# A change to a kernel

A Trainium2 kernel in raw Bass for eight cores. Each change is traced through the code before it is run; then its result is given, and at the end why.

## The inputs

From the reference program:

~~~python
kernel_name = 'mk_seq_preln_d1_jaxref_r8_b2f98b'
_drawn_inputs = setup_inputs
def setup_inputs(seed: int=0):
    np.random.seed(seed)
    _w = jnp.asarray
    def _L0_attn_setup():
        import jax, jax.numpy as jnp
        import numpy as np
        N_HEADS = 32
        ROPE_THETA = 10000.0
        def _rope_cos_sin(sl, head_dim, dtype):
            inv_freq = 1.0 / ROPE_THETA ** (jnp.arange(0, head_dim, 2, dtype=jnp.float32) / head_dim)
            pos = jnp.arange(sl, dtype=jnp.float32)
            freqs = pos[:, None] * inv_freq[None, :]
            emb = jnp.concatenate([freqs, freqs], axis=-1)
            return (jnp.cos(emb).astype(dtype), jnp.sin(emb).astype(dtype))
        def _rotate_half(x):
            h = x.shape[-1] // 2
            return jnp.concatenate([-x[..., h:], x[..., :h]], axis=-1)
        key = jax.random.key(seed)
        ks = jax.random.split(key, 5)
        bs, sl, hs = (2, 256, 512)
        scale = hs ** (-0.5)
        return {'hidden_states': jax.random.normal(ks[0], (bs, sl, hs), jnp.float32), 'wq': jax.random.normal(ks[1], (hs, hs), jnp.float32) * scale, 'wk': jax.random.normal(ks[2], (hs, hs), jnp.float32) * scale, 'wv': jax.random.normal(ks[3], (hs, hs), jnp.float32) * scale, 'wo': jax.random.normal(ks[4], (hs, hs), jnp.float32) * scale}
    _L0_attn_in = _L0_attn_setup()
    def _L0_ffn_setup():
        import jax, jax.numpy as jnp
        import numpy as np
        import math
        B, S, IN, OUT = (4, 256, 512, 512)
        E, R, K = (8, 64, 128)
        SCALE = 64.0 / 64.0
        MULTIPLIER = 1.0
        key = jax.random.key(seed)
        ks = jax.random.split(key, 6)
        return {'x': jax.random.normal(ks[0], (B, S, IN), jnp.float32), 'W_org': jax.random.normal(ks[1], (OUT, IN), jnp.float32) * 0.02, 'lora_down': jax.random.normal(ks[2], (E, IN, R), jnp.float32) * 0.02, 'lora_up': jax.random.normal(ks[3], (E, R, OUT), jnp.float32) * 0.02, 'lora_keys': jax.random.normal(ks[4], (E, K), jnp.float32), 'Wq': jax.random.normal(ks[5], (K, IN), jnp.float32) * 0.02}
    _L0_ffn_in = _L0_ffn_setup()
    _d = {'L0_attn_hidden_states': _L0_attn_in['hidden_states'], 'L0_attn_wq': _L0_attn_in['wq'], 'L0_attn_wk': _L0_attn_in['wk'], 'L0_attn_wv': _L0_attn_in['wv'], 'L0_attn_wo': _L0_attn_in['wo'], 'L0_ffn_W_org': _L0_ffn_in['W_org'], 'L0_ffn_lora_down': _L0_ffn_in['lora_down'], 'L0_ffn_lora_up': _L0_ffn_in['lora_up'], 'L0_ffn_lora_keys': _L0_ffn_in['lora_keys'], 'L0_ffn_Wq': _L0_ffn_in['Wq']}
    _x0 = _d['L0_attn_hidden_states']
    _d['L0_attn_hidden_states'] = jax.random.normal(jax.random.fold_in(jax.random.key(seed), 1), (2, 1024, 512), dtype=_x0.dtype)
    del _x0
    return _d
def setup_inputs(seed=0):
    import zlib
    import numpy as np
    out = dict(_drawn_inputs(seed))
    spreads = {}
    factors = {'L0_ffn_lora_keys': 23.6, 'L0_ffn_Wq': 27.221}
    for name, (base, spread) in spreads.items():
        noise = np.random.default_rng([zlib.crc32(name.encode()), seed]).standard_normal(out[name].shape)
        drawn = base * np.exp(spread * noise) if base else spread * noise
        out[name] = jnp.asarray(drawn.astype(out[name].dtype))
    for name, factor in factors.items():
        out[name] = (out[name] * factor).astype(out[name].dtype)
    return out
~~~

## The kernel

This version passes the check below. Parts that the changes do not touch are left out, as marked.

~~~python
from contextlib import ExitStack
import concourse.bass as bass
from concourse import mybir
ALU = mybir.AluOpType
ACT = mybir.ActivationFunctionType
AX = mybir.AxisListType
F32 = mybir.dt.float32
F32R = mybir.dt.float32r
BF16 = mybir.dt.bfloat16
P = 128
CORES = 8
HEADS = 32
THETA = 10000.0
EPS = 1e-5
EXPERTS, RANK, KEY = 8, 64, 128
EARLY_BLOCKS = {1: [(0, 0)], 2: [(0, 1)], 3: [(1, 0)], 4: [(1, 1)], 9: [(0, 2)], 10: [(1, 2)], 11: [(2, 0), (2, 1)]}
DMA = 16
def wait(eng, sem, value):
    if value > 0:
        eng.wait_ge(sem, value)
class Sizes:
    def __init__(s, seq, dim):
        s.S, s.D = seq, dim
        s.HD = dim // HEADS
        s.HALF = s.HD // 2
        s.DC = dim // P
        s.CT = 512
        s.NC = seq // s.CT
        s.TT = s.CT // P
        s.KT = seq // P
        s.SG = HEADS // 16
# ... lines 32 to 42 stand in the diff
    pe.matmul(out, a_hi, b_lo, start=False, stop=False, **how)
    return pe.matmul(out, a_lo, b_hi, start=False, stop=last, **how)
NEWTON_STEPS = 4
def rsqrt_newton(dve, small, s_step, base, s_sqrt, roots):
# ... lines 47 to 50 left out
    dve.tensor_tensor(t, t, v, ALU.mult).then_inc(s_step, 1)
    dve.wait_ge(s_step, base + 2)
    dve.scalar_tensor_tensor(out=t, in0=t, scalar=0.25, in1=h, op0=ALU.mult, op1=ALU.add).then_inc(s_step, 1)
    dve.wait_ge(s_step, base + 3)
    dve.reciprocal(r, t).then_inc(s_step, 1)
    dve.wait_ge(s_step, base + 4)
# ... lines 57 to 95 stand in the diff
        s.s_neg = sem("neg_steps")
        s.s_rows = [sem(f"neg_rows_loaded{n}") for n in range(z.NC)]
        def tiles(qc):
# ... lines 99 to 116 stand in the diff
            if kind == "turn":
                s.turn_at[g, what] = k
        s.last_tile = {(g, t[0]): k for k, (kind, g, t) in enumerate(s.items) if kind == "tile"}
    def slot(s, g, step):
        lo, hi = s.span[g]
        early = s.LEFT if (g, step) == (0, 0) else 0
        return min(lo + s.SLOTS[step], hi) - early, min(lo + s.SLOTS[step + 1], hi)
    def fill(s, pe, banks, lo, hi):
        z = s.z
        for k in range(lo, hi):
            kind, g, what = s.items[k]
            par, bank = g % 2, banks[k % 3]
# ... lines 129 to 148 stand in the diff
    def take(s, dve, banks, lo, hi):
        z = s.z
        for k in range(lo, hi):
            kind, g, what = s.items[k]
# ... lines 153 to 163 stand in the diff
            else:
                for j in range(heads):
                    scores = bank[:, j * width:(j + 1) * width]
                    ins = dve.tensor_tensor_reduce(out=scores, in0=scores, in1=s.c["causal"][:, z.CT - width:],
                                                   scale=1.0, scalar=-3e38, op0=ALU.add, op1=ALU.max,
                                                   accum_out=to[:, j:j + 1])
                ins.then_inc(s.s_taken, 1)
# ... lines 171 to 183 stand in the diff
        s.all = sb("values", [P, z.NC, z.G, z.TT, z.GH * z.HD], F32)
        s.group = [sb(f"v_group{n}", [P, z.KT, z.GH, 2 * z.HD], F32) for n in range(2)]
        s.s_ones = sem("v_ones_ready")
        s.s_group = sem("v_group_chunk_ready")
    def copy(s, pool, g, chunk):
        z = s.z
# ... lines 190 to 195 stand in the diff
    def __init__(s, nc, z, c, sb, sem):
        s.z, s.c = z, c
        s.LAST = z.G // 2 - 1
        s.raw = sb("out_raw", [P, z.NC, z.CT], F32)
        s.sums = sb("sums", [P, z.GH * z.S // P], F32)
# ... lines 201 to 203 left out
        s.inv_last = sb("last_inverse_sums", [P, z.TT, z.GH], F32)
        s.attn_last = sb("last_attn_turned", [P, z.TT, z.GH, z.HD], F32)
        s.hi = sb("attn_hi", [P, z.DC, z.S], F32R)
        s.lo = sb("attn_lo", [P, z.DC, z.S], F32R)
# ... lines 208 to 218 left out
        s.s_rows = sem("last_attn_turned_back")
# ... lines 220 to 223 left out
    def rows_out(s, sp, g):
        sp.wait_ge(s.s_raw, s.z.NC * (g + 1))
        sp.dma_start(s.bounce[g].rearrange("h r t -> (h r) t"),
                     s.raw[:, :, :].rearrange("p c t -> p (c t)")).then_inc(s.s_bounce, DMA)
    def rows_in(s, sp, g):
        z, half = s.z, 64 * (g % 2)
        sp.wait_ge(s.s_bounce, DMA * (g + 1))
        wait(sp, s.s_back, DMA * g)
        sp.dma_start(s.sums[:, :], s.bounce[g][:, z.HD].rearrange("h (x y) -> h x y", x=P // z.GH)).then_inc(s.s_sums, DMA)
        wait(sp, s.s_div, g // 2)
        sp.dma_start(s.num[half:half + 64, :], s.bounce[g][:, 0:z.HD]).then_inc(s.s_num, DMA)
# ... lines 235 to 240 left out
    def inverse_in(s, sp, g):
        z, half = s.z, 64 * (g % 2)
        sp.wait_ge(s.s_back, DMA * (g + 1))
        one = s.inverse[g:g + 1].rearrange("a h t -> h a t").broadcast_to([z.GH, z.HD, z.S])
# ... lines 245 to 268 left out
    def turn_last(s, pe, chunk, bank):
        z = s.z
        pe.wait_ge(s.s_raw, z.NC * (z.G - 1) + chunk + 1)
        for t in range(z.TT):
            mm = pe.transpose(bank[:, t * P:(t + 1) * P], s.raw[:, chunk, t * P:(t + 1) * P], s.c["ident"][:, :])
        mm.then_inc(s.s_turned, 1)
    def divide_last(s, dve, chunk, bank):
        z = s.z
        rows = bank[:, :].rearrange("p (t h r) -> p t h r", t=z.TT, h=z.GH)
# ... lines 278 to 284 left out
    def turn_back(s, pe, chunk, bank):
        pe.wait_ge(s.s_last, chunk + 1)
        for t in range(s.z.TT):
            mm = pe.matmul(bank[64:, t * P:(t + 1) * P], s.attn_last[:, t].rearrange("p h f -> p (h f)"), s.c["ident"][:, :],
# ... lines 289 to 300 left out
def project_tile(pe, z, c, finish, bank, n, blocks):
    cols = slice(n * P, (n + 1) * P)
    for k in blocks:
        pe.wait_ge(finish.s_lo, k + 1 + (n // z.TT + 1 if k == finish.LAST else 0))
        mm = exact_product(pe, bank, finish.hi[:, k, cols], finish.lo[:, k, cols], c["wo_hi"][:, k], c["wo_lo"][:, k],
                           k == 0, k == finish.LAST, skip_group_check=True)
    return mm
def layer_kernel(nc, z, x, w_in, rope, w_o, w_org, down_t, up, keys_t, wq, out):
    with ExitStack() as keep:
        def sb(name, shape, dt):
            return keep.enter_context(nc.sbuf_tensor(name, shape, dt))
        def sem(name):
            return keep.enter_context(nc.semaphore(name))
        c = {
            "ident": sb("ident", [P, P], F32),
            "ident_b": sb("ident_b", [P, P], BF16),
# ... lines 317 to 321 left out
        stacks = Stacks(nc, z, sb, sem)
        row_max = RowMax(nc, z, c, stacks, sb, sem)
        values = Values(z, sb, sem)
        project_phase(nc, z, c, x, w_in, rope, stacks, row_max, values)
        for name, blocks, width in (("wo", z.DC, z.D), ("down", z.ER, z.D), ("w_org", 1, z.D), ("up", z.ER, P),
                                    ("wq", 1, z.D), ("keys", 1, EXPERTS)):
# ... lines 328 to 333 left out
        singles = [keep.enter_context(nc.psum_tensor(f"bank{n}", [P, z.CT], F32)) for n in range(4, 8)]
        attention_phase(nc, z, c, x, (w_o, down_t, w_org, up, wq, keys_t), stacks, row_max, values, finish, pairs, singles)
        banks = [pair[:, n] for pair in pairs for n in range(2)] + [bank[:, :] for bank in singles]
        ffn_phase(nc, z, c, values, finish, banks, out)
def project_phase(nc, z, c, x, w_in, rope, stacks, row_max, values):
    NU = z.NU
    QKC = 2 * z.D
    with ExitStack() as ctx:
        def sb(name, shape, dt):
# ... lines 343 to 353 stand in the diff
        xlo = sb("xlo", [P, z.NC, z.DC, z.CT], F32R)
# ... lines 355 to 361 stand in the diff
        pt = ctx.enter_context(nc.psum_tensor("pt", [P, 2, z.DC, P], F32))
        pu = ctx.enter_context(nc.psum_tensor("pu", [P, 2, 2, z.CT], F32))
        pv = ctx.enter_context(nc.psum_tensor("pv", [P, z.D], F32))
        spare = ctx.enter_context(nc.psum_tensor("spare_bank", [P, z.CT], F32))
# ... lines 366 to 368 left out
        s_wlo = [sem(f"wlo_ready{n}") for n in range(3)]
# ... lines 370 to 373 left out
        s_xn = sem("xn_ready")
        s_tr = sem("transposed")
        s_xhi = sem("xhi_ready")
        s_xlo = sem("xlo_ready")
        s_unit = sem("unit_projected")
        s_v = sem("v_projected")
# ... lines 380 to 396 stand in the diff
        MAX_CUTS = [lo + (hi - lo) * n // CUTS for n in range(CUTS + 1)]
        block = ctx.enter_context(nc.Block())
        def late_slot(n):
# ... lines 400 to 403 left out
        def _(sp):
            def load_x(i):
                wait(sp, s_xn, z.TT * i)
                for t in range(z.TT):
                    row = i * z.CT + t * P
                    sp.dma_start(xin[:, t, :], x[row:row + P, :]).then_inc(s_x[t], DMA)
            def store_parts(i, p):
# ... lines 411 to 427 stand in the diff
                for k in range(z.DC):
                    sp.dma_start(wraw[k][:, cols], w_in[k * P:(k + 1) * P, cols]).then_inc(s_wraw[n], DMA)
                if n < z.NC:
                    sp.dma_start(table[:, n], rope[n]).then_inc(s_table[n], DMA)
            load_x(1)
            for p in range(NU - 1):
# ... lines 434 to 436 left out
            store_parts(0, NU - 1)
            store_parts(1, 0)
            store_parts(1, 1)
            for g in range(2):
                load_first_stacks(g, 1)
# ... lines 442 to 455 stand in the diff
            return buf[:, i, :, t * P:(t + 1) * P]
        @block.gpsimd
        def _(pool):
            pool.memset(c["ident"][:, :], 0.0).then_inc(s_setup, 1)
            pool.memset(c["ident_b"][:, :], 0.0).then_inc(s_setup, 1)
            pool.memset(c["causal"][:, :], 0.0).then_inc(s_setup, 1)
            pool.wait_ge(s_setup, 3)
            for m in (c["ident"], c["ident_b"]):
                pool.affine_select(out=m[:, :], in_=m[:, :], compare_op=ALU.not_equal, fill=1.0, base=0,
                                   pattern=[[-1, P]], channel_multiplier=1).then_inc(c["s_const"], 1)
            pool.affine_select(out=c["causal"][:, z.CT - P:], in_=c["causal"][:, z.CT - P:], compare_op=ALU.is_ge, fill=-3e38,
                               base=0, pattern=[[-1, P]], channel_multiplier=1).then_inc(c["s_const"], 1)
            def rotate(i):
                for u in range(NU):
# ... lines 470 to 476 stand in the diff
                    pool.tensor_tensor(ro[:, 1], pr[:, 2], pr[:, 3], ALU.add).then_inc(s_rot, 1)
                    if n:
                        rest_of(n - 1)
# ... lines 480 to 507 stand in the diff
        @block.scalar
        def _(act):
# ... lines 510 to 512 left out
            def upper(i, t):
                act.wait_ge(s_tr, z.TT * i + t + 1)
# ... lines 515 to 529 stand in the diff
            def whole_hi(n, blocks=range(z.DC)):
                act.wait_ge(s_wraw[n], DMA * z.DC)
                for k in blocks:
                    act.copy(whi[:, k, SECTIONS[n]], wraw[k][:, SECTIONS[n]]).then_inc(s_whi, 1)
# ... lines 534 to 542 left out
            for i in range(z.NC):
                for p in range(NU):
                    if i == 1 and p:
                        store_v(AFTER_UNIT[p - 1][0])
                    if i == 0 and p in (1, 2):
# ... lines 548 to 557 stand in the diff
                    row_max.load_rows(act, 0, 0)
        @block.vector
        def _(dve):
            def ln_stats(i):
                base = LN_STEPS * i
                for t in range(z.TT):
                    dve.wait_ge(s_x[t], DMA * (i + 1))
                    ins = dve.bn_stats(stats[:, t, :], xin[:, t, :])
# ... lines 566 to 572 left out
            def ln_apply(i):
                rsqrt_newton(dve, [small[:, n] for n in range(4)], s_ln, LN_STEPS * i + 3, s_sqrt, i + 1)
                wait(dve, s_tr, z.TT * i)
                for t in range(z.TT):
                    dve.tensor_scalar(xn[:, t, :], xin[:, t, :], mv[:, t, 0:1], small[:, 3, t:t + 1],
                                      ALU.subtract, ALU.mult).then_inc(s_xn, 1)
            def lower(i, t):
                dve.wait_ge(s_xhi, z.TT * i + t + 1)
                dve.tensor_tensor(x_tile(xlo, i, t), turned(i, t), x_tile(xhi, i, t).bitcast(F32),
                                  ALU.subtract).then_inc(s_xlo, 1)
            def products(i, u, half):
                n = NU * i + u
                a, b = pu[:, u % 2, 0, :], pu[:, u % 2, 1, :]
                if half == 0:
                    dve.wait_ge(s_unit, n + 1)
                    wait(dve, s_rot, 2 * n - 2)
                    dve.tensor_tensor(prod[:, u % 2, 0], a, table[:, i, 0], ALU.mult)
                    dve.tensor_tensor(prod[:, u % 2, 1], b, table[:, i, 1], ALU.mult).then_inc(s_prod, 1)
                else:
                    dve.tensor_tensor(prod[:, u % 2, 2], b, table[:, i, 0], ALU.mult)
                    dve.tensor_tensor(prod[:, u % 2, 3], a, table[:, i, 1], ALU.mult).then_inc(s_prod, 1)
            def units(i, first=0):
                dve.wait_ge(s_table[i], DMA)
                for u in range(first, NU):
# ... lines 597 to 599 left out
                        lower(1, 2 * u - 2)
                        lower(1, 2 * u - 1)
# ... lines 602 to 613 stand in the diff
                lower(0, t)
            ln_stats(1)
            dve.wait_ge(s_table[0], DMA)
# ... lines 617 to 621 left out
            row_max.take(dve, max_banks, MAX_CUTS[0], MAX_CUTS[-1])
        @block.tensor
        def _(pe):
            pe.wait_ge(c["s_const"], 3)
            def transpose(i, t):
                pe.wait_ge(s_xn, z.TT * i + t + 1)
                wait(pe, s_xlo, i * (z.TT + t - 1))
                for k in range(z.DC):
                    mm = pe.transpose(turned(i, t)[:, k, :], xn[:, t, k * P:(k + 1) * P], c["ident"][:, :])
                mm.then_inc(s_tr, 1)
            def first_half_unit(out, col):
# ... lines 633 to 635 left out
                for k in range(z.DC):
                    pe.wait_ge(s_wlo[0], k + 1)
                    pe.matmul(out, wlo[:, k, col], xhi[:, 0, k], start=False, stop=False)
                pe.wait_ge(s_xlo, z.TT)
                for k in range(z.DC):
                    mm = pe.matmul(out, whi[:, k, col], xlo[:, 0, k], start=False, stop=(k == z.DC - 1))
                return mm
            def unit(i, p):
                n, u = NU * i + p, ORDER[i][p]
                wait(pe, s_prod, 2 * n - 2)
                for half in range(2):
                    col = slice(u * 2 * P + half * P, u * 2 * P + (half + 1) * P)
                    if n == 0 and half == 0:
                        mm = first_half_unit(pu[:, 0, 0, :], col)
                        continue
                    for k in range(z.DC):
                        if i == 0 and half == 0 and u % z.SG == 0:
                            pe.wait_ge(s_wlo[u // z.SG], k + 1)
                        mm = exact_product(pe, pu[:, p % 2, half, :], whi[:, k, col], wlo[:, k, col],
                                           xhi[:, i, k], xlo[:, i, k], k == 0, k == z.DC - 1)
                mm.then_inc(s_unit, 1)
            def project_v(n, k):
# ... lines 658 to 664 left out
                mm = exact_product(pe, v_bank(n), x_tile(xhi, i, t)[:, k], x_tile(xlo, i, t)[:, k],
# ... lines 666 to 668 left out
            def fill_maxima(lo, hi):
                for k in range(lo, hi):
                    kind, _, what = row_max.items[k]
# ... lines 672 to 695 left out
def attention_phase(nc, z, c, x, weights, stacks, row_max, values, finish, st, singles):
    STEPS = [(qc, kb) for qc in range(z.NC) for kb in range(z.TT * (qc + 1))]
# ... lines 698 to 702 left out
    def q0(step):
        qc, kb = STEPS[step]
        return max(0, kb - z.TT * qc) * P
    with ExitStack() as ctx:
        def sb(name, shape, dt):
            return ctx.enter_context(nc.sbuf_tensor(name, shape, dt))
        def sem(name):
            return ctx.enter_context(nc.semaphore(name))
        qs, ks = stacks.q, stacks.k
# ... lines 712 to 726 left out
        def evacuate(eng, copy, g, qc):
            eng.wait_ge(s_pv, NS * g + (z.TT if qc == 0 else NS))
            wait(eng, finish.s_bounce, DMA * g)
            copy(finish.raw[:, qc, :], po[:, :]).then_inc(finish.s_raw, 1)
        @block.sync
        def _(sp):
            def load_stacks(g, tc):
                last_reader = NS - 1 if tc else NS - 1 - z.TT
                wait(sp, s_qk, 2 * (NS * (g - 2) + last_reader + 1))
                stacks.load(sp, g, tc)
            def load_residual():
                sp.wait_ge(values.s_group, z.NC * z.G)
                sp.dma_start(values.residual(), x.rearrange("(t p) d -> p t d", p=P)).then_inc(c["s_residual"], DMA)
            for g in range(z.G):
                if 0 < g < z.G - 1:
                    load_stacks(g + 1, 1)
                if g > 0:
                    finish.rows_out(sp, g - 1)
                    finish.rows_in(sp, g - 1)
# ... lines 746 to 752 stand in the diff
                    finish.inverse_out(sp, g - 1)
                    finish.inverse_in(sp, g - 1)
            load_residual()
        @block.gpsimd
        def _(pool):
            def mask(g, step):
                pool.wait_ge(s_exp, 2 * (NS * g + step) + 2)
                t = probs[step % RING][:, :, 0:P]
                pool.affine_select(out=t, in_=t, compare_op=ALU.is_ge, fill=0.0, base=0,
                                   pattern=[[0, z.GH], [1, P]], channel_multiplier=-1).then_inc(s_mask, 1)
            def split_rest(name, k):
                pool.wait_ge(s_hi, pieces.index((name, k)) + 1)
                pool.tensor_tensor(c[name + "_lo"][:, k], c[name][:, k], c[name + "_hi"][:, k].bitcast(F32),
                                   ALU.subtract).then_inc(s_lo, 1)
            for g in range(z.G):
                pair = (g - 3) // 2
                for step in range(NS):
                    if step in MASKED:
                        mask(g, step)
                    if step == 3 and g + 1 < z.G:
                        wait(pool, s_pv, NS * g)
# ... lines 774 to 783 left out
        def _(act):
            def exps(g, step, pair):
                n = NS * g + step
                w = z.CT - q0(step)
                wait(act, s_pv, n - RING + 1)
                act.wait_ge(s_qk, 2 * n + pair + 1)
                act.activation(probs[step % RING][:, 2 * pair:2 * pair + 2, 0:w], st[pair][:, :, 0:w],
                               ACT.Exp, scale=z.HD ** -0.5).then_inc(s_exp, 1)
            for g in range(z.G):
                pair = (g - 3) // 2
                for step in range(NS):
# ... lines 795 to 806 left out
                    if step == 3 and g in SPLIT:
                        act.wait_ge(c["s_weights"], DMA * len(WEIGHTS))
                        for name, k in SPLIT[g]:
                            act.copy(c[name + "_hi"][:, k], c[name][:, k]).then_inc(s_hi, 1)
            evacuate(act, act.copy, z.G - 1, 1)
        @block.vector
        def _(dve):
# ... lines 814 to 831 left out
        def _(pe):
            def scores(g, step, pair):
# ... lines 834 to 845 stand in the diff
                qc, kb = STEPS[step]
                pe.wait_ge(s_exp, 2 * n + 2)
                if step in MASKED:
                    pe.wait_ge(s_mask, len(MASKED) * g + MASKED.index(step) + 1)
                if kb == 0:
                    wait(pe, finish.s_raw, z.NC * g + qc)
                    if qc == 0:
                        pe.wait_ge(values.s_group, z.NC * (g + 1))
                for h in range(z.GH):
                    mm = pe.matmul(po[32 * h:32 * h + 32, q0(step):], vg[g % 2][:, kb, h, :],
                                   probs[step % RING][:, h, 0:z.CT - q0(step)],
                                   start=(kb == 0), stop=(kb == z.TT * (qc + 1) - 1))
                mm.then_inc(s_pv, 1)
            def fill_up(step):
# ... lines 860 to 863 left out
                for n, k in EARLY_BLOCKS.get(step, ()):
                    if k == 0:
                        pe.wait_ge(row_max.s_taken, len(row_max.items))
                        if early[n] is turned:
# ... lines 868 to 878 stand in the diff
                    row_max.fill(pe, max_banks, lo, a)
                    scores(g, step, 1)
                    row_max.fill(pe, max_banks, a, d)
# ... lines 882 to 885 left out
                    row_max.fill(pe, max_banks, d, hi)
                    if g == z.G - 1:
# ... lines 888 to 890 left out
def ffn_phase(nc, z, c, values, finish, bank, out):
    ER = z.ER
    NT = z.KT
    BT = z.TT
# ... lines 895 to 897 left out
    with ExitStack() as ctx:
        def sb(name, shape, dt):
            return ctx.enter_context(nc.sbuf_tensor(name, shape, dt))
        def sem(name):
            return ctx.enter_context(nc.semaphore(name))
# ... lines 903 to 908 left out
        xn, ot, w_t = c["wo"], c["down"][:, 0:z.NC, :], c["down"][:, z.NC, :]
# ... lines 910 to 921 left out
        py = [bank[n] for n in (7, 5, 6, 4, 2, 3, 0, 1)]
# ... lines 923 to 929 left out
        s_ones = sem("ones_set")
# ... lines 931 to 934 left out
        s_xn = sem("xn2_ready")
        s_tr = sem("transposed2")
# ... lines 937 to 948 left out
        s_wlo = sem("w_ffn_lo_ready")
# ... lines 950 to 1097 left out
        def _(pe):
# ... lines 1099 to 1103 left out
            def transpose(n):
                pe.wait_ge(s_xn, n + 1)
                wait(pe, s_xlo, n - BT + 1)
                for k in range(z.DC):
                    mm = pe.transpose(turns[n % BT][:, k, :], xn[:, n % BT, k * P:(k + 1) * P], c["ident"][:, :])
                mm.then_inc(s_tr, 1)
# ... lines 1110 to 1112 left out
                pe.matmul(pout[chunk][:, at:at + P], row_tile(n)[:, 0:P], c["ident"][:, :],
                          start=(at == 0), stop=False, skip_group_check=True)
# ... lines 1115 to 1132 left out
            for n in range(LATE, NT):
                pe.wait_ge(s_xn, n + 1)
                for k in range(z.DC):
                    mm = pe.matmul(psum[:, k:k + 1], xn[:, n % BT, k * P:(k + 1) * P], ones_column,
# ... lines 1137 to 1140 left out
            for k in range(z.DC):
                mm = pe.matmul(scores, total[:, k:k + 1], gate_w[:, k], start=(k == 0), stop=(k == z.DC - 1))
# ... lines 1143 to 1148 left out
            for r in range(ER):
                pe.wait_ge(s_ulo, r + 1)
                mm = exact_product(pe, pd, up_hi[:, r], up_lo[:, r], down[0][:, r], down[1][:, r], r == 0, r == ER - 1)
# ... lines 1152 to 1156 left out
            for chunk, cols in enumerate(HALVES):
                for k in range(z.DC):
                    if chunk == 0:
                        pe.wait_ge(s_wlo, k + 1)
                    mm = exact_product(pe, pout[chunk], wf_hi[:, k], wf_lo[:, k], xt_hi[:, k, cols], xt_lo[:, k, cols],
                                       False, k == z.DC - 1, skip_group_check=True)
                mm.then_inc(s_final, 1)
def _rotation_tables(z):
# ... lines 1165 to 1167 left out
    both = np.stack([np.cos(angle), np.sin(angle)]).astype(np.float32)
    rows = np.tile(np.repeat(both.transpose(2, 0, 1), z.GH, axis=0), (4, 1, 1))
    return np.ascontiguousarray(rows.reshape(P, 2, z.NC, z.CT).transpose(2, 0, 1, 3))
def kernel(L0_attn_hidden_states, L0_attn_wq, L0_attn_wk, L0_attn_wv, L0_attn_wo, L0_ffn_W_org,
# ... lines 1172 to 1182 left out
    def core_arrays(core):
        batch, block = divmod(core, per_batch)
        order = np.roll(np.arange(dim), -block * P)
        own = order[:P]
        xb = x[batch][:, order]
        w_q, w_k, w_v = (np.asarray(w)[order] for w in (L0_attn_wq, L0_attn_wk, L0_attn_wv))
        arrays = {
# ... lines 1190 to 1193 left out
            "w_org": np.asarray(L0_ffn_W_org)[own][:, order],
            "down_t": np.asarray(L0_ffn_lora_down).transpose(0, 2, 1).reshape(EXPERTS * RANK, dim)[:, order],
            "up": np.asarray(L0_ffn_lora_up).reshape(EXPERTS * RANK, dim)[:, own],
            "keys_t": np.asarray(L0_ffn_lora_keys).T,
            "wq": np.asarray(L0_ffn_Wq)[:, order],
# ... lines 1199 to 1205 stand in the diff
    result = run_bass_kernel_spmd(nc, in_maps, core_ids=list(range(CORES)))
    columns = [r["y"].T for r in result.results]
    return np.stack([np.concatenate(columns[b * per_batch:(b + 1) * per_batch], axis=1) for b in range(batches)])
~~~

## The check

Each version is built for the chip and then run in the instruction-level simulator with its race detector on. The run must end, and the outputs must be finite and agree with the reference within bounds. A version can fail by a data race, a semaphore race, a deadlock, NaN or inf, wrong values, a read of memory that it has not written, or a refusal by the build. The simulator fills memory that was never written with NaN and refuses most reads of bytes that still belong to an earlier tile.

## Change 1, to the kernel above

~~~diff
--- before.py
+++ after.py
@@ -32,11 +32,11 @@
         s.NU = 2 * s.SG
         s.GH = 4
         s.G = HEADS // s.GH
-        s.ROWS = 6 * s.HD
+        s.ROWS = 3 * s.HD
+        s.PAIRS = s.GH // 2
         s.ER = EXPERTS * RANK // P
-Q_RUNS = [(0, 3), (0, 2), (0, 1)]
-K_PARTS = [(0, 3), (1, 2), (2, 1)]
-STACK_LOADS = len(Q_RUNS) + len(K_PARTS)
+STACK_LOADS = 8
+LANE = 64
 MP = 2
 def exact_product(pe, out, a_hi, a_lo, b_hi, b_lo, first, last, **how):
     pe.matmul(out, a_hi, b_hi, start=first, stop=False, **how)
@@ -57,39 +57,41 @@
 class Stacks:
     def __init__(s, nc, z, sb, sem):
         s.z = z
-        s.q = [sb(f"q_stack{n}", [P, z.NC, z.GH, z.CT], BF16) for n in range(2)]
-        s.k = [sb(f"k_stack{n}", [P, z.NC, z.GH, z.CT], BF16) for n in range(2)]
+        s.q = [sb(f"q_stack{n}", [P, z.NC, z.PAIRS, z.CT], F32R) for n in range(2)]
+        s.k = [sb(f"k_stack{n}", [P, z.NC, z.PAIRS, z.CT], F32R) for n in range(2)]
         s.s_loaded = [[sem(f"stack_loaded{n}_{qc}") for qc in range(z.NC)] for n in range(2)]
         s.s_qk = sem("scores_ready")
         s.s_ones = sem("k_stack_ones_ready")
-        s.parts = {n: nc.dram_tensor(f"{n}_parts", [z.NC * z.G, 3, 2, z.HALF, z.GH, z.CT], BF16,
+        s.parts = {n: nc.dram_tensor(f"{n}_parts", [z.NC * z.G, 2, 2, z.HALF, z.GH, z.CT], F32,
                                      kind="Internal").ap() for n in "qk"}
+    def set_ones(s, pool):
+        z = s.z
+        for n in range(2):
+            for lane in range(2):
+                wait(pool, s.s_ones, 2 * n + lane)
+                pool.memset(s.k[n][LANE * lane + 32:LANE * (lane + 1), :, :, :].bitcast(F32), 1.0).then_inc(s.s_ones, 1)
     def load(s, sp, g, tc):
         z, par = s.z, g % 2
-        own_q, own_k = (s.parts[n][g + tc * z.G].rearrange("s f e h t -> (s f e) (h t)") for n in "qk")
-        row = 0
-        for part, n in Q_RUNS:
-            sp.dma_start(s.q[par][row:row + z.HD * n, tc].rearrange("p h t -> p (h t)"),
-                         own_q[z.HD * part:z.HD * (part + n)]).then_inc(s.s_loaded[par][tc], DMA)
-            row += z.HD * n
-        row = 0
-        for part, times in K_PARTS:
-            src = own_k[z.HD * part:z.HD * (part + 1)].rearrange("(a p) t -> a p t", a=1)
-            sp.dma_start(s.k[par][row:row + z.HD * times, tc].rearrange("p h t -> p (h t)"),
-                         src.broadcast_to([times, z.HD, z.GH * z.CT])).then_inc(s.s_loaded[par][tc], DMA)
-            row += z.HD * times
+        done = s.s_loaded[par][tc]
+        for lane in range(2):
+            own_q, own_k = (s.parts[n][g + tc * z.G].rearrange("s f e (p z) t -> z (s f e) p t", z=2)[lane] for n in "qk")
+            q, k = (t[par][LANE * lane:LANE * lane + z.ROWS, tc].bitcast(F32) for t in (s.q, s.k))
+            sp.dma_start(q[0:2 * z.HD], own_q).then_inc(done, DMA)
+            sp.dma_start(q[2 * z.HD:], own_q[0:z.HD]).then_inc(done, DMA)
+            sp.dma_start(k[0:z.HD], own_k[0:z.HD]).then_inc(done, DMA)
+            sp.dma_start(k[z.HD:], own_k).then_inc(done, DMA)
     def loaded(s, eng, g, tc):
         eng.wait_ge(s.s_loaded[g % 2][tc], DMA * STACK_LOADS * (g // 2 + 1))
 class RowMax:
-    LEFT = 1
-    SLOTS = [0, 4, 7, 10, 12, 17, 21, 25, 29, 33, 36, 38, 40]
+    LEFT = 2
+    SLOTS = [0, 5, 9, 11, 13, 17, 22, 26, 30, 34, 36, 38, 42]
     def __init__(s, nc, z, c, stacks, sb, sem):
         s.z, s.c, s.stacks = z, c, stacks
         s.ROWS = MP * z.GH * z.TT
-        s.top = sb("row_max", [P, 2, z.NC, z.GH, z.TT], F32)
-        s.top2 = sb("row_max_early_keys", [P, 2, z.GH, z.TT], F32)
-        s.neg = sb("neg_parts", [P, z.NC, MP, z.GH, z.TT], BF16)
-        s.rows = [sb(f"neg_rows{n}", [s.ROWS, P], BF16) for n in range(z.NC)]
+        s.top = sb("row_max", [P, 2, z.NC, 2, z.PAIRS, z.TT], F32)
+        s.top2 = sb("row_max_early_keys", [P, 2, 2, z.PAIRS, z.TT], F32)
+        s.neg = sb("neg_parts", [P, z.NC, 2, MP, z.PAIRS, z.TT], F32)
+        s.rows = [sb(f"neg_rows{n}", [s.ROWS, P], F32R) for n in range(z.NC)]
         s.s_item = sem("max_bank_filled")
         s.s_taken = sem("max_bank_read")
         s.s_comb = sem("max_combined")
@@ -99,18 +101,19 @@
             for qt in range(z.TT):
                 for kc in range(qc + 1):
                     width = z.CT if kc < qc else (qt + 1) * P
-                    n = z.CT // width
-                    for h in range(0, z.GH, n):
-                        yield qc, qt, kc, width, h, min(n, z.GH - h)
+                    n = min(z.CT // width, z.PAIRS)
+                    for pair in range(0, z.PAIRS, n):
+                        for lane in range(2):
+                            yield qc, qt, kc, width, lane, pair, n
         s.items, s.span, s.turn_at = [], {}, {}
         for g in range(-1, z.G):
             own = []
             if g + 1 < z.G:
                 own = [("tile", g + 1, t) for t in tiles(0)]
                 late = [("tile", g + 1, t) for t in tiles(1)]
-                own += late[:5] + [("turn", g + 1, 0)] + late[5:]
+                own += late[:6] + [("turn", g + 1, 0)] + late[6:]
             if g >= 0:
-                own.insert(3, ("turn", g, 1))
+                own.insert(4, ("turn", g, 1))
             s.span[g] = (len(s.items), len(s.items) + len(own))
             s.items += own
         for k, (kind, g, what) in enumerate(s.items):
@@ -129,20 +132,21 @@
             wait(pe, s.s_taken, k - 2)
             if kind == "turn":
                 pe.wait_ge(s.s_neg, MP * (z.NC * g + what + 1))
-                pe.transpose(bank[0:s.ROWS, 0:P // 2].bitcast(BF16), s.neg[:, what].rearrange("p s h t -> p (s h t)"),
-                             s.c["ident_b"][:, :]).then_inc(s.s_item, 1)
+                pe.matmul(bank[0:s.ROWS, 0:P], s.neg[:, what].rearrange("p z s h t -> p (z s h t)"), s.c["ident"][:, :],
+                          start=True, stop=True).then_inc(s.s_item, 1)
                 continue
-            qc, qt, kc, width, h0, heads = what
+            qc, qt, kc, width, lane, pair, heads = what
+            rows = slice(LANE * lane, LANE * lane + z.ROWS)
             for j in range(heads):
-                mm = pe.matmul(bank[:, j * width:(j + 1) * width], s.stacks.q[par][0:z.ROWS, qc, h0 + j, qt * P:(qt + 1) * P],
-                               s.stacks.k[par][0:z.ROWS, kc, h0 + j, 0:width],
+                mm = pe.matmul(bank[:, j * width:(j + 1) * width], s.stacks.q[par][rows, qc, pair + j, qt * P:(qt + 1) * P],
+                               s.stacks.k[par][rows, kc, pair + j, 0:width],
                                start=(j == 0), stop=True, skip_group_check=True)
             mm.then_inc(s.s_item, 1)
     def negate(s, dve, g, qc):
         base = MP * (s.z.NC * g + qc)
-        m = s.top[:, g % 2, qc].rearrange("p h t -> p (h t)")
-        part = [s.neg[:, qc, n].rearrange("p h t -> p (h t)") for n in range(MP)]
-        dve.tensor_scalar(part[0], m, -1.0, None, ALU.mult).then_inc(s.s_neg, 1)
+        m = s.top[:, g % 2, qc].rearrange("p z h t -> p z (h t)")
+        part = [s.neg[:, qc, :, n].rearrange("p z h t -> p z (h t)") for n in range(MP)]
+        dve.tensor_scalar(part[0].bitcast(F32R), m, -1.0, None, ALU.mult).then_inc(s.s_neg, 1)
         dve.wait_ge(s.s_neg, base + 1)
         dve.scalar_tensor_tensor(out=part[1], in0=m, scalar=-1.0, in1=part[0],
                                  op0=ALU.mult, op1=ALU.subtract).then_inc(s.s_neg, 1)
@@ -153,11 +157,11 @@
             par, bank = g % 2, banks[k % 3]
             dve.wait_ge(s.s_item, k + 1)
             if kind == "turn":
-                wait(dve, s.s_rows[what], DMA * g)
-                dve.tensor_copy(s.rows[what][:, :], bank[0:s.ROWS, 0:P // 2].bitcast(BF16)).then_inc(s.s_taken, 1)
+                wait(dve, s.s_rows[what], 2 * DMA * g)
+                dve.tensor_copy(s.rows[what][:, :], bank[0:s.ROWS, 0:P]).then_inc(s.s_taken, 1)
                 continue
-            qc, qt, kc, width, h, heads = what
-            to = (s.top2[:, par] if kc < qc else s.top[:, par, qc])[:, h:h + heads, qt]
+            qc, qt, kc, width, lane, pair, heads = what
+            to = (s.top2[:, par] if kc < qc else s.top[:, par, qc])[:, lane, pair:pair + heads, qt]
             if kc < qc:
                 dve.reduce_max(to, bank[:, 0:heads * width].rearrange("p (h k) -> p h k", h=heads),
                                AX.X).then_inc(s.s_taken, 1)
@@ -171,13 +175,17 @@
             if k == s.last_tile[g, qc]:
                 dve.wait_ge(s.s_taken, k + 1)
                 if qc > 0:
-                    m = s.top[:, par, qc].rearrange("p h t -> p (h t)")
-                    dve.tensor_tensor(m, m, s.top2[:, par].rearrange("p h t -> p (h t)"), ALU.max).then_inc(s.s_comb, 1)
+                    m = s.top[:, par, qc].rearrange("p z h t -> p (z h t)")
+                    dve.tensor_tensor(m, m, s.top2[:, par].rearrange("p z h t -> p (z h t)"), ALU.max).then_inc(s.s_comb, 1)
                     dve.wait_ge(s.s_comb, g + 1)
                 s.negate(dve, g, qc)
     def load_rows(s, act, g, qc):
         act.wait_ge(s.s_taken, s.turn_at[g, qc] + 1)
-        act.dma_start(s.stacks.q[g % 2][s.z.ROWS:s.z.ROWS + MP, qc], s.rows[qc][:, :]).then_inc(s.s_rows[qc], DMA)
+        half = s.ROWS // 2
+        for lane in range(2):
+            at = LANE * lane + s.z.ROWS
+            act.dma_start(s.stacks.q[g % 2][at:at + MP, qc].bitcast(F32),
+                          s.rows[qc][half * lane:half * (lane + 1), :].bitcast(F32)).then_inc(s.s_rows[qc], DMA)
 class Values:
     def __init__(s, z, sb, sem):
         s.z = z
@@ -190,6 +198,8 @@
         to = s.group[g % 2][:, chunk * z.TT:(chunk + 1) * z.TT, :, 0:z.HD]
         pool.tensor_copy(to.rearrange("p t h f -> p (t h) f"),
                          s.all[:, chunk, g].rearrange("p t (h f) -> p (t h) f", f=z.HD)).then_inc(s.s_group, 1)
+    def scratch(s):
+        return [s.all[:, n].rearrange("p g t f -> p (g t f)").rearrange("p (t d) -> p t d", t=s.z.TT) for n in range(2)]
     def residual(s):
         return s.all[:, :, :, :, :].rearrange("p c g t f -> p (c g t f)").rearrange("p (n d) -> p n d", n=s.z.KT)
 class Finish:
@@ -343,11 +353,10 @@
             return ctx.enter_context(nc.sbuf_tensor(name, shape, dt))
         def sem(name):
             return ctx.enter_context(nc.semaphore(name))
-        xin = stacks.q[0][:, :, :, :].rearrange("p c h t -> p (c h t)").bitcast(F32).rearrange("p (t d) -> p t d", t=z.TT)
-        xn = stacks.k[0][:, :, :, :].rearrange("p c h t -> p (c h t)").bitcast(F32).rearrange("p (t d) -> p t d", t=z.TT)
+        xin, xn = values.scratch()
         wraw = [sb(f"w_in{k}", [P, 3 * z.D], F32) for k in range(z.DC)]
-        parts = [sb(f"parts{n}", [P, 3, 2, z.CT], BF16) for n in range(2)]
-        parts.append(wraw[1][:, :].bitcast(BF16).rearrange("p (n e t) -> p n e t", n=3, e=2))
+        parts = [[sb(f"parts{n}_{half}", [P, 2, z.CT], F32R)[:, :, :] for half in ("hi", "lo")] for n in range(2)]
+        parts.append([wraw[n][:, 0:2 * z.CT].bitcast(F32R).rearrange("p (e t) -> p e t", e=2) for n in range(2)])
         whi = sb("whi", [P, z.DC, 3 * z.D], F32R)
         wlo = sb("wlo", [P, z.DC, 3 * z.D], F32R)
         xhi = sb("xhi", [P, z.NC, z.DC, z.CT], F32R)
@@ -355,7 +364,6 @@
         table = sb("table", [P, z.NC, 2, z.CT], F32)
         prod = sb("prod", [P, 2, 4, z.CT], F32)
         rot = sb("rot", [P, 2, 2, z.CT], F32)
-        rest = wraw[0][:, 0:2 * z.CT].rearrange("p (e t) -> p e t", e=2)
         stats = sb("stats", [P, z.TT, 6], F32)
         mv = sb("mv", [P, z.TT, 2], F32)
         small = sb("small", [P, 4, z.TT], F32)
@@ -380,17 +388,14 @@
         s_vout = sem("v_stored")
         s_prod = sem("products_ready")
         s_rot = sem("rotated")
-        s_p1 = sem("part1_ready")
-        s_rest = sem("rest_ready")
-        s_p2 = sem("part2_ready")
-        s_p3 = sem("part3_ready")
+        s_p1 = sem("upper_parts_ready")
+        s_p2 = sem("lower_parts_ready")
         s_put = [sem(f"parts_stored{n}") for n in range(3)]
         s_setup = sem("pool_setup")
         LN_STEPS = 3 + NEWTON_STEPS
-        POOL_PART3 = NU * z.NC - 2
         SECTIONS = [slice(n * z.D, (n + 1) * z.D) for n in range(3)]
         ORDER = [(0, 1, 2, 3), (0, 2, 1, 3)]
-        AFTER_UNIT = [(0, (0, 0)), (1, (0, 0)), (2, (0, 5)), (3, (5, 11))]
+        AFTER_UNIT = [(0, (0, 0)), (1, (0, 0)), (2, (0, 6)), (3, (6, 12))]
         LATE = list(range(z.TT, z.KT))
         CUTS = len(LATE) * z.DC
         lo, hi = AFTER_UNIT[-1][1][1], row_max.span[-1][1] - row_max.LEFT
@@ -411,17 +416,16 @@
                 n, u = NU * i + p, ORDER[i][p]
                 to = stacks.parts["qk"[u // z.SG]]
                 g = i * z.G + u % z.SG * z.GH
-                for part, ready in enumerate((s_p1, s_p2, s_p3)):
+                for part, ready in enumerate((s_p1, s_p2)):
                     sp.wait_ge(ready, n + 1)
                     for half in range(2):
                         dst = to[g:g + z.GH, part, half].rearrange("g e h t -> g (e h) t")
-                        sp.dma_start(dst, parts[n % 3][:, part, half, :]).then_inc(s_put[n % 3], DMA)
+                        sp.dma_start(dst, parts[n % 3][part][:, half, :].bitcast(F32)).then_inc(s_put[n % 3], DMA)
             def load_first_stacks(g, tc):
-                sp.wait_ge(s_xn, z.KT)
-                sp.wait_ge(s_tr, z.KT)
+                sp.wait_ge(stacks.s_ones, 4)
                 first = [NU * tc + p for p in range(NU) if ORDER[tc][p] % z.SG == 0]
                 for n in first:
-                    sp.wait_ge(s_put[n % 3], 6 * DMA * (n // 3 + 1))
+                    sp.wait_ge(s_put[n % 3], 4 * DMA * (n // 3 + 1))
                 stacks.load(sp, g, tc)
             load_x(0)
             for n, cols in enumerate(SECTIONS):
@@ -442,14 +446,11 @@
             store_parts(1, 2)
             store_parts(1, 3)
             for n in range(NU * z.NC - 3, NU * z.NC):
-                sp.wait_ge(s_put[n % 3], 6 * DMA * (n // 3 + 1))
+                sp.wait_ge(s_put[n % 3], 4 * DMA * (n // 3 + 1))
         def split_rest(eng, n, k):
             cols = SECTIONS[n]
             eng.wait_ge(s_whi, n * z.DC + k + 1)
             eng.tensor_tensor(wlo[:, k, cols], wraw[k][:, cols], whi[:, k, cols].bitcast(F32), ALU.subtract).then_inc(s_wlo[n], 1)
-        def part3(eng, n):
-            eng.wait_ge(s_p2, n + 1)
-            eng.tensor_tensor(parts[n % 3][:, 2], rest[:, :, :], parts[n % 3][:, 1], ALU.subtract).then_inc(s_p3, 1)
         def turned(i, t):
             return pu[:, 1, t - 2].rearrange("p (k t) -> p k t", k=z.DC) if i == 0 and t > 1 else pt[:, t % 2]
         def x_tile(buf, i, t):
@@ -470,7 +471,7 @@
                     n = NU * i + u
                     pr, ro = prod[:, u % 2], rot[:, u % 2]
                     wait(pool, s_p1, n - 1)
-                    wait(pool, s_rest, n - 1)
+                    wait(pool, s_p2, n - 1)
                     pool.wait_ge(s_prod, 2 * n + 1)
                     pool.tensor_tensor(ro[:, 0], pr[:, 0], pr[:, 1], ALU.subtract).then_inc(s_rot, 1)
                     pool.wait_ge(s_prod, 2 * n + 2)
@@ -480,28 +481,18 @@
                 if i == z.NC - 1:
                     rest_of(NU * z.NC - 1)
             def rest_of(n):
-                if n == 0:
-                    for section in range(2):
-                        pool.wait_ge(s_wlo[section], z.DC)
-                wait(pool, s_p3, n)
                 pool.wait_ge(s_p1, n + 1)
-                pool.tensor_tensor(rest[:, :, :], rot[:, n % 2], parts[n % 3][:, 0], ALU.subtract).then_inc(s_rest, 1)
-                if n >= POOL_PART3:
-                    part3(pool, n)
+                pool.tensor_tensor(parts[n % 3][1], rot[:, n % 2], parts[n % 3][0].bitcast(F32), ALU.subtract).then_inc(s_p2, 1)
             for n in range(2):
                 for k in range(z.DC):
                     split_rest(pool, n, k)
             for n in range(2):
                 pool.memset(values.group[n][:, :, :, z.HD:], 1.0).then_inc(values.s_ones, 1)
             pool.wait_ge(values.s_ones, 2)
-            pool.memset(stacks.k[1][z.ROWS:, :, :, :], 1.0).then_inc(stacks.s_ones, 1)
-            pool.wait_ge(stacks.s_ones, 1)
+            stacks.set_ones(pool)
+            pool.wait_ge(stacks.s_ones, 4)
             rotate(0)
             rotate(1)
-            pool.wait_ge(s_tr, z.KT)
-            pool.wait_ge(s_p3, NU * z.NC)
-            pool.memset(stacks.k[0][z.ROWS:, :, :, :], 1.0).then_inc(stacks.s_ones, 1)
-            pool.wait_ge(stacks.s_ones, 2)
             for chunk in range(z.NC):
                 pool.wait_ge(s_vout, z.TT * (chunk + 1))
                 values.copy(pool, 0, chunk)
@@ -515,15 +506,12 @@
                 act.copy(x_tile(xhi, i, t), turned(i, t)).then_inc(s_xhi, 1)
             def part1(i, u):
                 n = NU * i + u
-                wait(act, s_put[n % 3], 6 * DMA * (n // 3))
+                wait(act, s_put[n % 3], 4 * DMA * (n // 3))
                 if n == 2:
                     for section in range(3):
                         act.wait_ge(s_wlo[section], z.DC)
                 act.wait_ge(s_rot, 2 * n + 2)
-                act.copy(parts[n % 3][:, 0], rot[:, n % 2]).then_inc(s_p1, 1)
-            def part2(i, u):
-                act.wait_ge(s_rest, NU * i + u + 1)
-                act.copy(parts[(NU * i + u) % 3][:, 1], rest[:, :, :]).then_inc(s_p2, 1)
+                act.copy(parts[n % 3][0], rot[:, n % 2]).then_inc(s_p1, 1)
             def store_v(n):
                 act.wait_ge(s_v, n + 1)
                 act.copy(values.all[:, n // z.TT, :, n % z.TT, :], v_bank(n).rearrange("p (g f) -> p g f", g=z.G)).then_inc(s_vout, 1)
@@ -548,10 +536,7 @@
                         upper(1, 2 * p - 2)
                         upper(1, 2 * p - 1)
                     part1(i, p)
-                    if i or p:
-                        part2(i, p - 1)
             store_v(AFTER_UNIT[-1][0])
-            part2(z.NC - 1, NU - 1)
             for n in LATE:
                 store_v(n)
                 if n == LATE[-2]:
@@ -602,12 +587,8 @@
                     if (i, u) == (0, 1):
                         for k in range(z.DC):
                             split_rest(dve, 2, k)
-                    if (i or u > 1) and (i, u) != (1, 3):
-                        part3(dve, NU * i + u - 2)
                     if i == 1:
                         row_max.take(dve, max_banks, *AFTER_UNIT[u][1])
-                    if i == 1 and u == 2:
-                        part3(dve, NU + 1)
             ln_stats(0)
             ln_apply(0)
             for t in range(z.TT):
@@ -746,7 +727,7 @@
                 if g + 2 < z.G:
                     load_stacks(g + 2, 0)
                 if g == 0:
-                    sp.wait_ge(row_max.s_rows[1], DMA)
+                    sp.wait_ge(row_max.s_rows[1], 2 * DMA)
                     for name, src in zip(WEIGHTS, weights):
                         sp.dma_start(c[name][:, :, :], src.rearrange("(a p) n -> p a n", p=P)).then_inc(c["s_weights"], DMA)
                 if g > 0:
@@ -834,12 +815,13 @@
                 n = NS * g + step
                 qc, kb = STEPS[step]
                 if kb == 0 and pair == 0:
-                    pe.wait_ge(row_max.s_rows[qc], DMA * (g + 1))
+                    pe.wait_ge(row_max.s_rows[qc], 2 * DMA * (g + 1))
                 wait(pe, s_exp, 2 * n + pair - 1)
-                for h in (2 * pair, 2 * pair + 1):
-                    mm = pe.matmul(st[pair][:, h % 2, 0:z.CT - q0(step)],
-                                   ks[g % 2][0:z.ROWS + MP, kb // z.TT, h, kb % z.TT * P:(kb % z.TT + 1) * P],
-                                   qs[g % 2][0:z.ROWS + MP, qc, h, q0(step):], start=True, stop=True)
+                for lane in range(2):
+                    rows = slice(LANE * lane, LANE * lane + z.ROWS + MP)
+                    mm = pe.matmul(st[pair][:, lane, 0:z.CT - q0(step)],
+                                   ks[g % 2][rows, kb // z.TT, pair, kb % z.TT * P:(kb % z.TT + 1) * P],
+                                   qs[g % 2][rows, qc, pair, q0(step):], start=True, stop=True)
                 mm.then_inc(s_qk, 1)
             def weigh(g, step):
                 n = NS * g + step
@@ -868,11 +850,12 @@
                             pe.wait_ge(finish.s_lo, finish.LAST + 2)
                     project_tile(pe, z, c, finish, early[n][:, :], n, [k])
             pe.wait_ge(values.s_ones, 2)
-            pe.wait_ge(stacks.s_ones, 2)
+            pe.wait_ge(stacks.s_ones, 4)
             for g in range(z.G):
                 for step in range(NS):
                     lo, hi = row_max.slot(g, step)
-                    a, d = lo + (hi - lo + 3) // 4, hi - (hi - lo) // 4
+                    a = min(lo + 2, hi)
+                    d = max(a, hi - (hi - lo - 2) // 2 + (hi - lo) % 2) if hi - lo > 4 else hi
                     if g + 1 < z.G and step in (0, z.TT):
                         stacks.loaded(pe, g + 1, step // z.TT)
                     scores(g, step, 0)
@@ -1199,7 +1182,7 @@
         }
         return {"in_" + n: np.ascontiguousarray(a) for n, a in arrays.items()}
     in_maps = [core_arrays(core) for core in range(CORES)]
-    nc = bacc.Bacc("TRN2", target_bir_lowering=False, num_devices=CORES)
+    nc = bacc.Bacc("TRN2", target_bir_lowering=False, num_devices=CORES, dynamic_dma_scratch_size=1024)
     args = [nc.dram_tensor(n, a.shape, mybir.dt.from_np(a.dtype), kind="ExternalInput").ap() for n, a in in_maps[0].items()]
     args.append(nc.dram_tensor("y", [P, seq], F32, kind="ExternalOutput").ap())
     layer_kernel(nc, z, *args)
~~~

### Trace

1. Hunks in order.
 - Sizes: `ROWS` 96→48, `PAIRS`=2, `STACK_LOADS`=8, `LANE`=64.
 - Stacks: q/k become F32R `[P,2,2,512]`, DRAM parts F32 with two parts; new `set_ones`; load uses two lanes.
 - RowMax: `LEFT`, `SLOTS`, top/neg/rows shapes, tile generator by lane, turn through an fp32 matmul, two row DMAs.
 - Values: `scratch()`.
 - Project: xin/xn move to `values.all`; parts are hi/lo pairs, the third in `wraw[0]`, `wraw[1]`; `s_rest`, `s_p3`, part2, part3 go; `s_put` counts 6→4.
 - Attention: `s_rows` waits double, scores read by lane, new `a`/`d`, `s_ones` 4.
 - Build: DMA scratch 1024.

2. Stack contents. HD=16, so `own_q` and `own_k` are `[32, 2, 512]` (hi 16, lo 16). `q[0:32]` takes hi,lo and `q[32:48]` takes hi; `k[0:16]` takes hi and `k[16:48]` takes hi,lo. Row products: hi·hi, lo·hi, hi·lo. The split `(p z)` with z=2 gives head = 2·pair+lane, and exps writes `probs[..][:, 2*pair:2*pair+2]` from `st[pair][:, :, 0:w]`, so heads agree with weigh's `h`. DMA count: 4×2=8, matching `STACK_LOADS`. HWDGE cannot cast; both sides are F32 by `bitcast(F32)`. Shapes hold.

3. Ones rows. Memsets cover partitions 32–63 and 96–127, overlapping data rows 32–47 and 96–111 that the load writes. Does a load precede a memset? `sp.wait_ge(stacks.s_ones, 4)` stands before each first load, and Pool reaches 4 before `rotate(0)`, with nothing that depends on SP's stack loads. Scores read rows 48,49 and 112,113; PE waits for 4 too. Closed.

4. Row tiles. The two lanes start at partitions 0 and 64, so they are different row tiles, and the Trainium skill's PSUM page says that such matmuls must not write one bank at once. In scores lane 0 writes `st[pair][:, 0]`, lane 1 `st[pair][:, 1]`; `banks = [pair[:, n] ...]` of 512 fp32 each makes these separate banks. In fill each item carries one lane, its j loop staying in it, and the next item takes the next of three banks. Reuse three items later waits for `s_taken` k-2. No bank is shared by lanes in flight. First start clears the bank, the second tile's disjoint columns find clear bits and overwrite.

5. Item counts. tiles(0): widths 128,256,384,512 give n=2,2,1,1, hence 2+2+4+4=12 items. `AFTER_UNIT` ends at 12. tiles(1): 4 per qt for kc=0 plus 12 = 28. Span -1: 12+28+1=41; spans 0–6: 42; span 7: 1. `SLOTS[-1]`=42 covers all. Turn (g,1) at index 4 lies in slot 0 (0..5), so all tiles(0) lie in indices 0–12, and `SLOTS[4]`=13 starts the late tiles just when `loaded(g+1, 1)` is waited for. Turn (g+1,0) is at 13+6=19, in step 5 (17..22), the same step as before (17 of 17..21). The act lines that call `load_rows` are left out, but both turns keep their steps.

6. Early slot. Project takes 12..39; slot (0,0) begins at 41-2=39. For 7 items: a=lo+2, d=hi-2+1=hi-1. For 5: d=hi-1+1=hi. For 4 or fewer, d=hi. For one item a=hi=d. Ranges stay ordered and none is dropped. In project, turn (0,0) is item 18; cuts reach 20 at 5 of 16, well before `load_rows(act,0,0)` after V tile 6.

7. Turn and negate. neg `[P,2,2,2,2,4]`: `neg[:, what]` flattens to 32 columns in order z,s,h,t. The fp32 matmul with ident gives `[32,128]`; lane z is rows 16z..16z+15, ordered s,pair,t, which is the element order of `q[at:at+2, qc]` (2×2×512=2048). part[0] is rounded to F32R, part[1] is the remainder; `s_neg` orders the two. `rows` is overwritten only at `2*DMA*g`, meaning both previous DMAs landed. Printed waits use 2*DMA throughout. top and top2 indices `[:, lane, pair:pair+heads, qt]` are `[P, heads]`. The second matmul input, ident, is F32 with neg F32. Fine.

8. xin/xn in values. `all[:, n]` is 8·4·64=2048 words = 4·512. Is xin read after `store_v(0)` writes it? V tile 0 follows unit (1,0), which needs every `xhi[:,1]` column, thus all transposes of i=1, thus `s_xn` 8 after DVE's last xin read. The chain DVE→PE→Act (`s_v`) orders it. xn (`all[:,1]`) is first overwritten by tile 4, after the same transposes. `load_x(1)` waits `s_xn` 4. Closed.

9. Part buffers. Unit n: Pool writes rot, Act copies hi after `s_rot` 2n+2 and `s_put[n%3]` 64·(n//3); Pool writes lo after `s_p1` n+1, so it inherits the store wait for n-3. The rot slot waits for `s_p1` and `s_p2` n-1: for n=2 both 1, lo(0) issued in iteration 1. n=7: both 6; lo(7) at the end. No cycle. Stores: 2 parts×2 halves=4 DMAs, count 64. Third buffer: `wraw[0]`,`wraw[1]` columns 0..1023; at n=2 Act waits for all `s_wlo`, whose producers are the last visible readers. Pool's write to `wraw[1]` follows `s_p1` 3. The old n=0 wait belonged to `rest`, which is gone.

10. Space, project phase, bytes per partition: wraw, whi, wlo 3×24576=73728; parts, xhi, xlo, prod 4×16384=65536; table, rot 16384; stacks 32768; values 16384+8192; constants, rows and small ones about 3650. About 216600. Against about 212,800 with the default scratch of 16384 it would not fit, but the scratch of 1024 leaves about 228,000. No Pool DMA is printed, and SP/Act DMAs have no SBUF ring. Whether the builder takes 1024 is not shown otherwise.

11. F32R legality. The stacks are filled with F32 views: memset 1.0 (exact), DMAs of bits rounded by earlier F32R writes (Act copy, Pool subtract, DVE copy). Values are already rounded. A builder check on the producer's dtype would be the remaining hazard; the Trainium skill does not say. Two roundings keep scores near fp32, and the maxima use the same rows.

12. Stack reuse: loads for g+2 wait on `s_qk` after step 7 or 11 of g; fills of g ran in g-1, earlier in PE order. Weighed together, no fault was found. Riskiest access: `store_v` overwriting xin in `values.all`, closed by `act.wait_ge(s_v, n + 1)` behind unit (1,0). The forecast is a pass, with the F32R producer rule and scratch size as residual doubts.

Verdict before the run: it passes the check (chance of passing: 80 in 100).

### Result

The version passed the check. It also gave the right result on a Trainium2 chip.

## Why change 1 passed

A near version failed with a data race:

~~~text
RaceCondition: Serialization hazard (Pool instruction with Q7 core 2 writing SBUF partitions 32-47 then Pool instruction with Q7 core 0 writing SBUF partitions 32-47): the earlier instruction is Pool instruction #21 and engine Pool is only synchronized with Pool instructions through #11 when the current instruction issues; two Q7 cores both reading, or both writing, the same 16 SBUF partitions at the same time can corrupt data and hang the Pool engine (seen on trn2 hardware). Make the Pool engine wait for the earlier instruction's completion before it issues the current one.
Earlier instruction:
[cut]
~~~

From that version to this one:

~~~diff
--- before.py
+++ after.py
@@ -69,4 +69,5 @@
         for n in range(2):
             for lane in range(2):
+                wait(pool, s.s_ones, 2 * n + lane)
                 pool.memset(s.k[n][LANE * lane + 32:LANE * (lane + 1), :, :, :].bitcast(F32), 1.0).then_inc(s.s_ones, 1)
     def load(s, sp, g, tc):
@@ -488,5 +489,7 @@
             for n in range(2):
                 pool.memset(values.group[n][:, :, :, z.HD:], 1.0).then_inc(values.s_ones, 1)
+            pool.wait_ge(values.s_ones, 2)
             stacks.set_ones(pool)
+            pool.wait_ge(stacks.s_ones, 4)
             rotate(0)
             rotate(1)
~~~

The most fragile place is `set_ones`, which adds Pool memsets starting at partitions 32 and 96 among Pool instructions whose operands start at partition 0. In a Pool compute instruction the Q7 cores are counted from the operand's start partition (settled fact). So core 2 of a full-height instruction and core 0 of a memset starting at 32 both serve partitions 32-47.

The near version lacked three waits, and its message reports just this: core 2 writing 32-47, then core 0 writing 32-47, where the earlier instruction is #21 and Pool is synchronized only through #11 when the later one issues. The likely pair is `pool.memset(values.group[n][:, :, :, z.HD:], 1.0)` followed by the first memset of `set_ones`. The two write different buffers; the message's rule is about sharing the 16 partitions. `pool.wait_ge(values.s_ones, 2)` before `stacks.set_ones(pool)` removes it.

On the other side, `pool.wait_ge(stacks.s_ones, 4)` keeps the full-height subtract of `rotate(0)` from meeting an unfinished offset memset. The `s_prod` waits there do not cover the memsets. That reverse pair was not run. The in-loop `wait(pool, s.s_ones, 2 * n + lane)` orders the four memsets among themselves. Memsets of one lane use the same cores for the same partitions, and the two lanes touch disjoint ones, so by this rule it looks like extra safety. Removing it alone was not run. Chip correctness rests on the reported chip run, not on the simulator.

The trace in hindsight. The forecast was right, but the trace never closed the real risk. Step 3 checked the ones memsets only against the stack loads and PE. It used `stacks.s_ones` 4 as data readiness, and did not ask which Q7 core serves partitions 32-47 in neighbouring Pool instructions, nor mention `values.s_ones` 2.

The 12, 28, 41 and 42 items and the turn at 19 in 17..22 hold. Of the 216600 bytes, the 212992 for the large buffers hold; the 3650 for constants and small buffers cannot be recounted in full, since some of their declarations are left out.

Step 8 leans on the left-out order of `project_v` on PE, and step 5 on left-out act lines. The pass settles step 10's doubt about the 1024 scratch and step 11's about an F32R producer rule.

To carry over. When a change adds a Pool compute instruction whose operand starts at a partition other than its neighbours' start, check on both sides that Pool waits for the earlier one's completion, even where the buffers differ.
